# A change to a kernel

A Trainium2 kernel in raw Bass. Each change is traced through the code before it is run; then its result is given, and at the end why.

## The inputs

The reference program's inputs, by name, type and shape:

~~~text
x: float32 [64, 128, 128]
adj: float32 [64, 128, 128]
nodemask: float32 [64, 128]
L0_gnn_W: float32 [128, 128]
L0_gnn_a: float32 [4, 64]
L1_gnn_eps: float32 [1]
L1_gnn_W1: float32 [128, 256]
L1_gnn_b1: float32 [256]
L1_gnn_W2: float32 [256, 128]
L1_gnn_b2: float32 [128]
L2_gnn_weight: float32 [128, 128]
L2_gnn_bias: float32 [128]
L3_gnn_weight: float32 [5, 128, 128]
L3_gnn_w_ih: float32 [384, 128]
L3_gnn_w_hh: float32 [384, 128]
L3_gnn_b_ih: float32 [384]
L3_gnn_b_hh: float32 [384]
~~~

## The kernel

This version passes the check below. Parts that the changes do not touch are left out, as marked.

~~~python
from contextlib import ExitStack
import concourse.bass as bass
from concourse import mybir
from concourse.alu_op_type import AluOpType as ALU
ACT = mybir.ActivationFunctionType
AXIS = mybir.AxisListType
F32 = mybir.dt.float32
F16 = mybir.dt.float16
BF16 = mybir.dt.bfloat16
I32 = mybir.dt.int32
GRAPHS, NODES, DIM = 64, 128, 128
HEADS = 4
HEAD_DIM = DIM // HEADS
HIDDEN = 256
GRU_STEPS = 5
GATES = 3
GROUP = 4
GROUPS = GRAPHS // GROUP
COLS = GROUP * NODES
STREAMS = 4
ROUNDS = GROUPS // STREAMS
BANKS = 4
SLOTS = STREAMS * GRU_STEPS
LOOP_FROM = 2
EPS = 1e-5
SLOPE = 0.2
MASKED = -(2.0 ** 120)
LO_ROW = 32
SCALE_EXP = 12
SCORE_EXP = 7
LEAST = 2.0 ** -60
def mm(nc, out, lhsT, rhs, start=True, stop=True):
    return nc.tensor.matmul(out, lhsT, rhs, start=start, stop=stop)
def build(nc, io):
    with ExitStack() as ctx:
        def sb(name, shape, dt=F32):
            return ctx.enter_context(nc.sbuf_tensor(name, shape, dt))
# ... lines 38 to 40 left out
        t["h0T"] = sb("h0T", [128, GRAPHS, NODES])
        t["ident"] = sb("ident", [128, 128])
# ... lines 43 to 55 left out
        t["gru_w"] = sb("gru_w", [128, 2, GRU_STEPS + 1, GATES * DIM], F16)
        t["gates_b"] = sb("gates_b", [128, 9])
        t["mask"] = sb("mask", [128, GRAPHS])
        psum = ctx.enter_context(nc.psum_tensor("psum", [128, 2, BANKS, 512], F32))
        with ExitStack() as until_gru:
            gru = GruWeights(nc, io, t, psum, until_gru)
            prologue(nc, io, t, psum, gru)
            first_layers(nc, io, t, psum, gru)
        gru_layer(nc, io, t, psum)
B_R, B_Z, B_NZ, B_IN, B_HN, UNSCALE, N_UNSCALE, SCALE, E_UNSCALE = range(9)
def chain(eng, link):
    done = [0]
    def linked(ins):
        done[0] += 1
        ins.then_inc(link, 1)
        eng.wait_ge(link, done[0])
    return linked
def power_of_two(v, linked, largest, bits, exp, scale, unscale):
    linked(v.tensor_copy(bits[:, 0:1], largest.bitcast(I32)))
    linked(v.tensor_scalar(bits[:, 1:2], bits[:, 0:1], 0x7F800000, None, ALU.bitwise_and))
    linked(v.tensor_scalar(bits[:, 2:3], bits[:, 1:2], -1.0, float((254 + exp) << 23), ALU.mult, ALU.add))
    linked(v.tensor_scalar(bits[:, 3:4], bits[:, 1:2], float(-(exp << 23)), None, ALU.add))
    linked(v.tensor_copy(scale, bits[:, 2:3].bitcast(F32)))
    linked(v.tensor_copy(unscale, bits[:, 3:4].bitcast(F32)))
class GruWeights:
    def __init__(self, nc, io, t, psum, ctx):
        def sb(name, shape, dt=F32):
            return ctx.enter_context(nc.sbuf_tensor(name, shape, dt))
        def sem(name):
            return ctx.enter_context(nc.semaphore(name))
        self.nc, self.t = nc, t
        self.P = psum[:, :, :, :].rearrange("p s b c -> p (s b) c")
        self.gw = sb("gw", [128, GRU_STEPS, DIM])
        self.wi = sb("wi", [128, GATES, DIM])
        self.wh = sb("wh", [128, GATES, DIM])
        self.gwT = sb("gwT", [128, GRU_STEPS, DIM])
        self.wiT = sb("wiT", [128, GATES * DIM])
        self.bi = sb("bi", [128, GATES])
        self.bh = sb("bh", [128, GATES])
        self.nm = sb("nm", [64, 128])
        self.gf = sb("gf", [128, GRU_STEPS + 1, GATES * DIM])
        self.tops = sb("tops", [128, GRU_STEPS + 1])
        self.top = sb("top", [128, 1])
        self.top1 = sb("top1", [1, 2])
        self.bits = sb("bits", [128, 4], I32)
        self.ones = sb("ones", [1, 128])
        self.loaded = sem("later_weights_loaded")
        self.turned = sem("weights_transposed")
        self.kept = sem("transposes_kept")
        self.fused = sem("gru_weights_fused")
        self.fused_kept = sem("gru_weights_kept")
        self.maxed = sem("row_max_kept_gru")
        self.scale_step = sem("scale_pe_gru")
        self.link = sem("vector_link_gru")
        self.scaled = sem("gru_weights_scaled")
        self.loads = [
            (self.gw[:, :, :], io["L3_gnn_weight"].rearrange("l d e -> d l e")),
            (self.wi[:, :, :], io["L3_gnn_w_ih"].rearrange("(t c) e -> c t e", t=GATES)),
            (self.wh[:, :, :], io["L3_gnn_w_hh"].rearrange("(t c) e -> c t e", t=GATES)),
            (t["W1"][:, :], io["L1_gnn_W1"][:, :]),
            (t["W2"][:, :, :], io["L1_gnn_W2"].rearrange("(t k) d -> k t d", t=2)),
            (t["b2"][:, :], io["L1_gnn_b2"][:].partition_broadcast(128)),
            (t["W3"][:, :], io["L2_gnn_weight"][:, :]),
            (t["b3"][:, :], io["L2_gnn_bias"][:].partition_broadcast(128)),
            (self.nm[:, :], io["nodemask"][:, :]),
        ]
        self.columns = [
            (t["b1"][:, :], io["L1_gnn_b1"].rearrange("(t p) -> p t", t=2)),
            (self.bi[:, :], io["L3_gnn_b_ih"].rearrange("(t p) -> p t", t=GATES)),
            (self.bh[:, :], io["L3_gnn_b_hh"].rearrange("(t p) -> p t", t=GATES)),
        ]
        self.all_loaded = 16 * (len(self.loads) + len(self.columns))
        self.fused_banks = [0, 1, 2, 3, 6]
        self.small_bank = 6
    def turn(self, pe):
        P, ident = self.P, self.t["ident"]
        pe.wait_ge(self.loaded, self.all_loaded)
        sources = [self.gw[:, l, :] for l in range(GRU_STEPS)] + [self.wi[:, k, :] for k in range(GATES)] + \
                  [self.wh[:, k, :] for k in range(GATES)]
        for k, src in enumerate(sources):
            self.nc.tensor.transpose(P[:, k // 4, k % 4 * 128:(k % 4 + 1) * 128], src, ident[:, :])
        self.nc.tensor.transpose(P[:, 2, 384:384 + GRAPHS], self.nm[:, :], ident[0:64, 0:64]).then_inc(self.turned, 1)
    def keep(self, dve):
        v, P = self.nc.vector, self.P
        dve.wait_ge(self.turned, 1)
        v.tensor_copy(self.gwT[:, 0:4, :], P[:, 0, :].rearrange("p (l e) -> p l e", l=4))
        v.tensor_copy(self.gwT[:, 4, :], P[:, 1, 0:128])
        v.tensor_copy(self.wiT[:, :], P[:, 1, 128:512])
        v.tensor_copy(self.gf[:, GRU_STEPS, :], P[:, 2, 0:384])
        v.tensor_copy(self.t["mask"][:, :], P[:, 2, 384:384 + GRAPHS]).then_inc(self.kept, 1)
    def fuse(self, pe):
        pe.wait_ge(self.kept, 1)
        for l, bank in enumerate(self.fused_banks):
            mm(self.nc, self.P[:, bank, 0:GATES * DIM], self.gwT[:, l, :], self.wiT[:, :]).then_inc(self.fused, 1)
    def keep_fused(self, dve):
        v = self.nc.vector
        for l, bank in enumerate(self.fused_banks):
            dve.wait_ge(self.fused, l + 1)
            v.tensor_copy(self.gf[:, l, :], self.P[:, bank, 0:GATES * DIM]).then_inc(self.fused_kept, 1)
            v.tensor_reduce(self.tops[:, l:l + 1], self.P[:, bank, 0:GATES * DIM], AXIS.X, ALU.max,
                            apply_absolute_value=True)
        v.tensor_reduce(self.tops[:, GRU_STEPS:], self.gf[:, GRU_STEPS, :], AXIS.X, ALU.max,
                        apply_absolute_value=True).then_inc(self.maxed, 1)
        dve.wait_ge(self.maxed, 1)
        v.tensor_reduce(self.top[:, 0:1], self.tops[:, :], AXIS.X, ALU.max).then_inc(self.maxed, 1)
    def turn_max(self, pe):
        pe.wait_ge(self.maxed, 2)
        self.nc.tensor.transpose(self.P[0:1, self.small_bank, 0:128], self.top[:, 0:1], self.t["ident"][:, :])\
            .then_inc(self.scale_step, 1)
    def whole_max(self, dve):
        v = self.nc.vector
        dve.wait_ge(self.scale_step, 1)
        v.tensor_reduce(self.top1[:, 1:2], self.P[0:1, self.small_bank, 0:128], AXIS.X, ALU.max).then_inc(self.maxed, 1)
        dve.wait_ge(self.maxed, 3)
        v.tensor_scalar(self.top1[:, 0:1], self.top1[:, 1:2], LEAST, None, ALU.max).then_inc(self.maxed, 1)
    def spread_max(self, pe):
        pe.wait_ge(self.maxed, 4)
        mm(self.nc, self.P[:, self.small_bank, 256:257], self.ones[:, :], self.top1[:, 0:1]).then_inc(self.scale_step, 1)
    def scale(self, dve):
        v, gb, bi, bh, gf = self.nc.vector, self.t["gates_b"], self.bi, self.bh, self.gf
        gru_w, scale = self.t["gru_w"], self.t["gates_b"][:, SCALE:SCALE + 1]
        linked = chain(dve, self.link)
        linked(v.tensor_tensor(gb[:, B_R:B_Z + 1], bi[:, 0:2], bh[:, 0:2], ALU.add))
        linked(v.tensor_scalar(gb[:, B_NZ:B_NZ + 1], gb[:, B_Z:B_Z + 1], -1.0, None, ALU.mult))
        linked(v.tensor_copy(gb[:, B_IN:B_IN + 1], bi[:, 2:3]))
        dve.wait_ge(self.scale_step, 2)
        power_of_two(v, linked, self.P[:, self.small_bank, 256:257], self.bits, SCALE_EXP, scale,
                     gb[:, UNSCALE:UNSCALE + 1])
        linked(v.tensor_scalar(gb[:, N_UNSCALE:N_UNSCALE + 1], gb[:, UNSCALE:UNSCALE + 1], -1.0, None, ALU.mult))
        linked(v.tensor_scalar(gb[:, B_HN:B_HN + 1], bh[:, 2:3], scale, None, ALU.mult))
        dve.sem_inc(self.scaled, 1)
    def split(self, dve):
        v, gf, gru_w = self.nc.vector, self.gf, self.t["gru_w"]
        scale = self.t["gates_b"][:, SCALE:SCALE + 1]
        v.tensor_scalar(gru_w[:, 0, :, :], gf[:, :, :], scale, None, ALU.mult).then_inc(self.scaled, 1)
        dve.wait_ge(self.scaled, 2)
        v.scalar_tensor_tensor(gru_w[:, 1, :, :], gf[:, :, :], scale, gru_w[:, 0, :, :], ALU.mult, ALU.subtract)
def prologue(nc, io, t, psum, gru):
    with ExitStack() as ctx:
        def sb(name, shape, dt=F32):
            return ctx.enter_context(nc.sbuf_tensor(name, shape, dt))
        def sem(name):
            return ctx.enter_context(nc.semaphore(name))
# ... lines 199 to 213 left out
        P = psum[:, :, :, :].rearrange("p s b c -> p (s b) c")
# ... lines 215 to 221 left out
        @block.sync
        def _(sp):
            for out, in_ in loads:
                sp.dma_start(out, in_).then_inc(loaded, 16)
            for out, in_ in gru.loads:
                sp.dma_start(out, in_).then_inc(gru.loaded, 16)
            with nc.allow_non_contiguous_dma(reason="bias vectors of 256 or 384 numbers, one per partition"):
                for out, in_ in gru.columns:
                    sp.dma_start(out, in_).then_inc(gru.loaded, 16)
        @block.gpsimd
        def _(pool):
            pool.memset(ones[:, :], 1.0).then_inc(made, 1)
            for k, eye in enumerate((t["ident"], t["ident16"], t["identb"])):
                pool.memset(eye[:, :], 0.0).then_inc(glink, 1)
                pool.wait_ge(glink, k + 1)
                pool.affine_select(out=eye[:, :], in_=eye[:, :], compare_op=ALU.not_equal, fill=1.0, base=0,
                                   pattern=[[-1, 128]], channel_multiplier=1).then_inc(made, 1)
            links = 3
            for pick, row in ((t["pick_i"], 0), (t["pick_j"], HEADS)):
                pool.memset(pick[:, :, :], 0.0).then_inc(glink, 1)
                links += 1
                for part in (0, LO_ROW):
                    pool.wait_ge(glink, links)
                    pool.affine_select(out=pick[:, :, :], in_=pick[:, :, :], compare_op=ALU.not_equal, fill=1.0,
                                       base=-(row + part), pattern=[[-1, HEADS], [0, 128]],
                                       channel_multiplier=1).then_inc(glink, 1)
                    links += 1
        @block.tensor
        def _(pe):
            pe.wait_ge(made, 2)
            pe.wait_ge(maxed, 1)
            nc.tensor.transpose(P[0:1, 0, 0:128], top[:, 0:1], t["ident"][:, :]).then_inc(scale_step, 1)
            pe.wait_ge(maxed, 2)
            mm(nc, P[:, 1, 0:1], ones[:, :], top1[:, 0:1]).then_inc(scale_step, 1)
        @block.vector
        def _(dve):
            linked = chain(dve, link)
            v = nc.vector
            v.memset(t["score_w"][:, :], 0.0)
            dve.wait_ge(loaded, 16 * len(loads))
            linked(v.tensor_tensor(wa[:, 0, :], t["W0"][:, :], a1[:, :], ALU.mult))
            linked(v.tensor_tensor(wa[:, 1, :], t["W0"][:, :], a2[:, :], ALU.mult))
            linked(v.tensor_reduce(was[:, :, :], wa[:, :, :].rearrange("p k (h d) -> p k h d", h=HEADS), AXIS.X, ALU.add))
            v.tensor_reduce(top[:, 0:1], was[:, :, :].rearrange("p k h -> p (k h)"), AXIS.X, ALU.max,
                            apply_absolute_value=True).then_inc(maxed, 1)
            linked(v.tensor_scalar(eps[:, :], eps[:, :], 1.0, None, ALU.add))
            dve.wait_ge(made, 2)
            linked(v.tensor_scalar(t["self_eye"][:, :], t["ident"][:, :], eps[:, 0:1], None, ALU.mult))
            dve.wait_ge(scale_step, 1)
            linked(v.tensor_reduce(top1[:, 1:2], P[0:1, 0, 0:128], AXIS.X, ALU.max))
            v.tensor_scalar(top1[:, 0:1], top1[:, 1:2], LEAST, None, ALU.max).then_inc(maxed, 1)
            dve.wait_ge(scale_step, 2)
            power_of_two(v, linked, P[:, 1, 0:1], bits, SCORE_EXP, top[:, 0:1],
                         t["gates_b"][:, E_UNSCALE:E_UNSCALE + 1])
            for row in (0, LO_ROW):
                linked(v.tensor_scalar(t["score_w"][:, row:row + 2 * HEADS], was[:, :, :].rearrange("p k h -> p (k h)"),
                                       top[:, 0:1], None, ALU.mult))
def first_layers(nc, io, t, psum, gru):
    with ExitStack() as ctx:
        def one(name, shape, dt=F32):
            return ctx.enter_context(nc.sbuf_tensor(name, shape, dt))
        def two(name, shape, dt=F32):
            return [one(f"{name}{s}", shape, dt) for s in range(2)]
        def sem(name):
            return ctx.enter_context(nc.semaphore(name))
        LAYERS = range(4)
# ... lines 288 to 353 left out
        B_EDGE, B_TURN, B_SUM, B_HW = 4, 5, 6, 7
        P = psum[:, :, :, :].rearrange("p s b c -> p (s b) c")
        BACKS = 4
        class Group:
            def __init__(self, p, q, back):
                self.p, self.q, self.back = p, q, back
                self.number = p * 2 + (q - back)
                self.odd = (q - back) % 2
                self.count = p * 2 + (q - back + 1)
                self.loads = p * 16 + 16 * ((q - back) // 2 + 1)
                self.exists = not isinstance(p, int) or 0 <= self.number < GROUPS
                self.all = bass.ds(self.number * GROUP, GROUP)
            def graph(self, g):
                return self.number * GROUP + g
            def graph_count(self, g):
                return self.number * GROUP + (g + 1)
            def half_count(self, g):
                return self.number * 2 + (g // 2 + 1)
            def before(self, n):
                return Group(self.p, self.q, self.back + n)
        def xs(group):
            return t["x"][:, group.all, :]
        def flat(x):
            return x.rearrange("p g n -> p (g n)")
        def slots(eng, slot):
            def one_slot(p, q, number=None):
                def at(back):
                    group = Group(p, q, back)
                    return group if group.exists else None
                slot(at, number)
            for p in range(LOOP_FROM):
                for q in range(2):
                    one_slot(p, q, p * 2 + q)
            with eng.Fori(LOOP_FROM, GROUPS // 2) as p:
                for q in range(2):
                    one_slot(p, q)
            for q in range(BACKS - 1):
                one_slot(GROUPS // 2, q)
        def wait_users(eng, *users):
            for signal, group in users:
                if group.exists:
                    eng.wait_ge(signal, group.count)
                    return
        def apart(eng, name):
            def wait_apart(signal, count):
                eng.wait_ge(signal, count)
                eng.sem_inc(passed[name], 1)
            return wait_apart
        block = ctx.enter_context(nc.Block())
        @block.sync
        def _(sp):
            def load(p, first):
                for q in range(2):
                    group = Group(p, q, 0)
                    if not first:
                        sp.wait_ge(x_loaded[q], 16 * p)
                    sp.dma_start(xs(group), io["x"][group.all].rearrange("g n d -> n g d")).then_inc(x_loaded[q], 16)
                    if not first:
                        sp.wait_ge(adjT_psum, group.before(2).count)
                        sp.wait_ge(gone_ready, group.before(2).count)
                        sp.wait_ge(edges_ready, group.before(2).count)
                    sp.dma_start(adj[q][:, :, :], io["adj"][group.all].rearrange("g n m -> n g m"))\
                        .then_inc(adj_loaded[q], 16)
            load(0, True)
            with sp.Fori(1, GROUPS // 2) as p:
                load(p, False)
        @block.gpsimd
        def _(pool):
            wait_apart = apart(pool, "gpsimd")
            def add_self(group):
                pool.wait_ge(adjT_ready, group.count)
                if group.before(2).exists:
                    pool.wait_ge(z_psum[0], group.before(2).count)
                pool.tensor_tensor(adjT1[group.odd][:, :, :], adjT[group.odd][:, :, :],
                                   t["self_eye"][:, :].unsqueeze(1).to_broadcast([128, GROUP, 128]), ALU.add)\
                    .then_inc(adjT1_ready, 1)
            def bias(group, n, b):
                wait_apart(y_ready[n + 1], group.count)
                pool.tensor_tensor(xs(group), xs(group), b[:, :].unsqueeze(1).to_broadcast([128, GROUP, DIM]), ALU.add)\
                    .then_inc(biased[n], 1)
            def less_max(group, g):
                pool.wait_ge(max_done, group.graph_count(g))
                pool.tensor_tensor(prob[:, g, :, :], prob[:, g, :, :],
                                   top[:, g, :].unsqueeze(2).to_broadcast([128, HEADS, NODES]),
                                   ALU.subtract).then_inc(shifted, 1)
            def normalise(group, n):
                wait_apart(var_ready[n], group.count)
                if n == 0 and group.before(1).exists:
                    wait_apart(yT_psum, group.before(1).count)
                pool.tensor_tensor(y[n][:, :, :], xs(group), mean_var[n][:, :, 0:1].to_broadcast([128, GROUP, DIM]),
                                   ALU.subtract).then_inc(centred[n // 3], 1)
                pool.wait_ge(rstd_ready[n], group.count)
                pool.wait_ge(centred[n // 3], group.count)
                pool.tensor_tensor(y[n][:, :, :], y[n][:, :, :],
                                   rstd[n][:, :].unsqueeze(2).to_broadcast([128, GROUP, DIM]), ALU.mult)\
                    .then_inc(y_ready[n], 1)
            def slot(at, number):
                if at(2):
                    add_self(at(2))
                if at(3):
                    bias(at(3), 1, t["b3"])
                if at(0):
                    normalise(at(0), 0)
                if at(1):
                    less_max(at(1), 0)
                    less_max(at(1), 1)
                if at(2):
                    bias(at(2), 0, t["b2"])
                if at(1):
                    less_max(at(1), 2)
                    less_max(at(1), 3)
                if at(3):
                    normalise(at(3), 3)
            pool.memset(eps_col[:, :], EPS).then_inc(constants, 1)
            for s in range(2):
                pool.memset(hW[s][:, :, :, HEAD_DIM:], 1.0).then_inc(constants, 1)
            pool.wait_ge(constants, 3)
            pool.wait_ge(gru.loaded, gru.all_loaded)
            slots(pool, slot)
        @block.tensor
        def _(pe):
            def turn(bank, src):
                for g in range(GROUP):
                    last = nc.tensor.transpose(P[:, bank, g * 128:(g + 1) * 128], src[:, g, :], t["ident"][:, :])
# ... lines 478 to 512 left out
                    last = nc.tensor.transpose(P[:, g, h * 128:(h + 1) * 128], prob[:, g, h, :], t["ident"][:, :])
                last.then_inc(probT_psum, 1)
            def attend(group, g):
                pe.wait_ge(probT_dve if g % 2 else probT_act, group.half_count(g))
                pe.wait_ge(hW_ready, group.count)
                for h in range(HEADS):
# ... lines 519 to 551 left out
            def turn_y3(group):
                pe.wait_ge(y_ready[3], group.count)
                wait_users(pe, (x_added[0], group.before(-1)), (h0T_kept, group.before(1)))
                turn(B_TURN, y[3]).then_inc(h0T_psum, 1)
            def slot(at, number):
                if number == 0:
                    gru.turn(pe)
                    gru.fuse(pe)
                if number == 2:
                    pe.wait_ge(gru.scaled, 1)
                if at(1):
                    project(at(1))
                if at(3):
                    neighbours(at(3), 1, B_EDGE, adjT[at(3).odd], adjT_ready)
                if at(1):
                    scores(at(1), 0)
                    scores(at(1), 1)
                if at(3):
                    out_1(at(3))
                if at(1):
                    scores(at(1), 2)
                    scores(at(1), 3)
                    turn_adj(at(1))
                if at(0):
                    turn_y0(at(0))
                if at(2):
                    neighbours(at(2), 0, B_SUM, adjT1[at(2).odd], adjT1_ready)
                if at(0):
                    score_terms(at(0))
                if number == 0:
                    gru.turn_max(pe)
                    gru.spread_max(pe)
                if at(2):
                    hidden(at(2), 1, B_SUM)
                    hidden(at(2), 0, B_TURN)
                if at(1):
                    turn_prob(at(1), 0)
                    turn_prob(at(1), 1)
                if at(2):
                    out_0(at(2))
                if at(1):
                    attend(at(1), 0)
                    turn_prob(at(1), 2)
                    turn_prob(at(1), 3)
                    attend(at(1), 1)
                    attend(at(1), 2)
                    attend(at(1), 3)
                if at(3):
                    turn_y3(at(3))
            pe.wait_ge(constants, 3)
            slots(pe, slot)
        @block.scalar
        def _(act):
            a = nc.scalar
            wait_apart = apart(act, "scalar")
            def rstd_of(group, n):
                act.wait_ge(var_ready[n], group.count)
                a.activation(log_var[n][:, :], mean_var[n][:, :, 1], ACT.Ln, bias=eps_col[:, 0:1]).then_inc(log_done[n], 1)
                act.wait_ge(log_done[n], group.count)
                a.activation(rstd[n][:, :], log_var[n][:, :], ACT.Exp, scale=-0.5).then_inc(rstd_ready[n], 1)
            def normalise(group, n):
                wait_apart(shift_ready[n], group.count)
# ... lines 614 to 617 left out
            def keep_hT(group):
                act.wait_ge(yT_psum, group.count)
                if group.before(1).exists:
                    act.wait_ge(e_psum, group.before(1).count)
                    act.wait_ge(hW_psum, group.before(1).count)
                a.activation(hT[:, :], P[:, B_TURN, :], ACT.Relu).then_inc(hT_ready, 1)
            def keep_e(group):
                act.wait_ge(e_psum, group.count)
                if group.before(2).exists:
                    act.wait_ge(score_ready, group.before(2).graph_count(GROUP - 1))
                a.copy(e_parts[group.odd][:, :], P[:, B_EDGE, :]).then_inc(e_hi, 1)
            def keep_hW(group):
                act.wait_ge(hW_psum, group.count)
                if group.before(2).exists:
                    act.wait_ge(att_psum, group.before(2).count)
                a.copy(hW[group.odd][:, :, :, 0:HEAD_DIM],
                       P[:, B_HW, :].rearrange("p (g h d) -> p g h d", g=GROUP, h=HEADS)).then_inc(hW_ready, 1)
            def keep_adjT(group):
                act.wait_ge(adjT_psum, group.count)
                if group.before(2).exists:
                    act.wait_ge(z_psum[1], group.before(2).count)
                a.copy(flat(adjT[group.odd][:, :, :]), P[:, B_HW, :]).then_inc(adjT_ready, 1)
            def slope(group, g):
                act.wait_ge(score_ready, group.graph_count(g))
                a.activation(prob[:, g, :, :].rearrange("p h m -> p (h m)"), P[:, g, :], ACT.Copy, scale=SLOPE)\
                    .then_inc(sloped, 1)
            def exponential(group, g):
                act.wait_ge(shifted, group.graph_count(g))
                a.activation(prob[:, g, :, :], prob[:, g, :, :], ACT.Exp, scale=t["gates_b"][:, E_UNSCALE:E_UNSCALE + 1])\
                    .then_inc(exp_done, 1)
            def keep_probT(group, g):
                act.wait_ge(probT_psum, group.graph_count(g))
                a.copy(probT[:, g, :, :].rearrange("p h n -> p (h n)"), P[:, g, :]).then_inc(probT_act, 1)
            def keep_z(group, n, bank):
                act.wait_ge(z_psum[n], group.count)
                a.copy(flat(zT[n][:, :, :]), P[:, bank, :]).then_inc(z_ready[n], 1)
            def keep_hidden(group, k, bank):
                act.wait_ge(hid_psum[k], group.count)
                a.activation(hid[:, k, :], P[:, bank, :], ACT.Relu, bias=t["b1"][:, k:k + 1]).then_inc(hid_ready[k], 1)
            def slot(at, number):
                if at(1):
                    keep_hW(at(1))
                if at(0):
                    rstd_of(at(0), 0)
                if at(3):
                    keep_z(at(3), 1, B_EDGE)
                if at(1):
                    slope(at(1), 0)
                if at(2):
                    rstd_of(at(2), 1)
                if at(1):
                    slope(at(1), 1)
                if at(2):
                    normalise(at(2), 1)
                if at(1):
                    slope(at(1), 2)
                if at(0):
                    keep_hT(at(0))
                if at(2):
                    keep_z(at(2), 0, B_SUM)
                if at(1):
                    slope(at(1), 3)
                    exponential(at(1), 0)
                    exponential(at(1), 1)
                if at(2):
                    keep_hidden(at(2), 1, B_SUM)
                    keep_hidden(at(2), 0, B_TURN)
                if at(0):
                    keep_e(at(0))
                if at(3):
                    rstd_of(at(3), 3)
                if at(1):
                    keep_probT(at(1), 0)
                    exponential(at(1), 2)
                    exponential(at(1), 3)
                    keep_probT(at(1), 2)
                    keep_adjT(at(1))
                if at(2):
                    rstd_of(at(2), 2)
                    normalise(at(2), 2)
                if at(3):
                    keep_h0T(at(3))
# ... lines 700 to 703 left out
            act.preload_act_table_set("natural_log_exp_and_others")
            act.wait_ge(constants, 3)
            act.wait_ge(gru.loaded, gru.all_loaded)
            slots(act, slot)
        @block.vector
        def _(dve):
            v = nc.vector
            wait_apart = apart(dve, "vector")
            def moments(group, n, signal, count):
                wait_apart(signal, count)
# ... lines 714 to 750 left out
            def divide(group):
# ... lines 752 to 755 left out
                v.tensor_tensor(att[:, :, :, :], sums[:, :, :, 0:HEAD_DIM],
                                rsum[:, :, :].unsqueeze(3).to_broadcast([128, GROUP, HEADS, HEAD_DIM]),
                                ALU.mult).then_inc(att_done, 1)
            def add_attended(group):
                dve.wait_ge(att_done, group.count)
                v.tensor_tensor(xs(group), xs(group), att[:, :, :, :].rearrange("p g h d -> p g (h d)"), ALU.add)\
                    .then_inc(x_attended, 1)
            def add_out(group, n, bank):
                dve.wait_ge(out_psum[n], group.count)
                dve.wait_ge(biased[n], group.count)
                v.tensor_tensor(xs(group), P[:, bank, :].rearrange("p (g d) -> p g d", g=GROUP), xs(group), ALU.add)\
                    .then_inc(x_added[n], 1)
            def slot(at, number):
                if number == 0:
                    gru.keep(dve)
                elif number == 2:
                    gru.scale(dve)
                elif number == 3:
                    gru.split(dve)
                if at(3):
                    moments(at(3), 2, x_added[0], at(3).count)
                if at(2):
                    keep_probT(at(2), 3)
                if at(3):
                    shift_of(at(3), 2)
                if at(0):
                    moments(at(0), 0, x_loaded[at(0).odd], at(0).loads)
                if at(2):
                    divide(at(2))
                    add_attended(at(2))
                    moments(at(2), 1, x_attended, at(2).count)
                if at(1):
                    leaky(at(1), 0)
                if at(2):
                    shift_of(at(2), 1)
                if at(0):
                    find_gone(at(0))
                if at(1):
                    leaky(at(1), 1)
                if at(3):
                    add_out(at(3), 1, B_EDGE)
                if at(1):
                    row_max(at(1), 0)
                    row_max(at(1), 1)
                    leaky(at(1), 2)
                    row_max(at(1), 2)
                    leaky(at(1), 3)
                if at(3):
                    moments(at(3), 3, x_added[1], at(3).count)
                if at(1):
                    row_max(at(1), 3)
                    find_edges(at(1))
                if number == 0:
                    gru.keep_fused(dve)
                if at(0):
                    keep_e_lo(at(0))
                if number == 0:
                    gru.whole_max(dve)
                if at(1):
                    keep_probT(at(1), 1)
                if at(2):
                    add_out(at(2), 0, B_TURN)
            slots(dve, slot)
def gru_layer(nc, io, t, psum):
    with ExitStack() as ctx:
        def each(name, shape, dt=F32):
            return [ctx.enter_context(nc.sbuf_tensor(f"{name}{s}", shape, dt)) for s in range(STREAMS)]
        def sem(name):
            return ctx.enter_context(nc.semaphore(name))
# ... lines 825 to 832 left out
        new = each("new", [128, COLS])
        final = each("final", [128, GROUP, NODES])
        out = each("out", [128, GROUP, DIM])
        hi_ready = sem("hi_ready")
# ... lines 837 to 853 left out
        mixed = sem("mixed")
        h_ready = sem("h_ready")
        passed = {e: sem(f"{e}_passed_gru") for e in ("vector", "gpsimd")}
        final_kept = sem("final_kept")
        back_psum = sem("back_psum")
        out_ready = sem("out_ready")
        stored = [sem(f"stored{s}") for s in range(STREAMS)]
        R, Z, N, T = range(BANKS)
        gb = t["gates_b"]
        def col(i):
            return gb[:, i:i + 1]
        class Slot:
            def __init__(self, p, i, s, back):
                self.now = (p, i, s)
                self.count = p * SLOTS + i * STREAMS + (s - back + 1)
                self.exists = not (isinstance(p, int) and isinstance(i, int)) or 0 < self.count <= SLOTS * ROUNDS
                if s < back:
                    s += STREAMS
                    if isinstance(i, int) and i == 0:
                        p, i = p - 1, GRU_STEPS
                    i = i - 1
                self.p, self.step, self.s = p, i, s - back
                self.bank = [psum[:, self.s % 2, b, :] for b in range(BANKS)]
                self.graph = p * (STREAMS * GROUP) + self.s * GROUP
        def group_count(p, s):
            return p * STREAMS + (s + 1)
        def group(p, s):
            return bass.ds(p * (STREAMS * GROUP) + s * GROUP, GROUP)
        def state(slot):
            return t["h0T"][:, group(slot.p, slot.s), :]
        def by_graph(x):
            return x.rearrange("p (g n) -> p g n", g=GROUP)
        def slots(eng, slot):
            def one_slot(p, i, s, ended):
                def at(back):
                    found = Slot(p, i, s, back)
                    return found if found.exists else None
                slot(at, s, ended)
            def one_step(p, i, ended=None):
                for s in range(STREAMS):
                    one_slot(p, i, s, ended)
            one_step(0, 0)
            with eng.Fori(1, GRU_STEPS) as i:
                one_step(0, i)
            with eng.Fori(1, ROUNDS) as p:
                one_step(p, 0)
                one_step(p, 1, ended=p - 1)
                with eng.Fori(2, GRU_STEPS) as i:
                    one_step(p, i)
            one_step(ROUNDS, 0, ended=ROUNDS - 1)
        block = ctx.enter_context(nc.Block())
        @block.tensor
        def _(pe):
            def gate(bank, which, step, parts, start=False, stop=False):
                for n, (w, m) in enumerate([(0, 0), (1, 0), (0, 1)]):
                    last = mm(nc, bank, t["gru_w"][:, w, step, which * DIM:(which + 1) * DIM], parts[:, m, :],
                              start and n == 0, stop and n == 2)
                return last
            def turn_parts(now, two_before):
                turn = now.bank[T].bitcast(F16).rearrange("p (m g c) -> p m g c", m=2, g=GROUP)
                if two_before:
                    pe.wait_ge(summed, two_before.count)
                pe.wait_ge(hi_ready, now.count)
                for m in range(2):
                    if m == 1:
                        pe.wait_ge(lo_ready, now.count)
                    for g in range(GROUP):
                        last = nc.tensor.transpose(turn[:, m, g, :], hp[now.s][:, m, g * 128:(g + 1) * 128],
                                                   t["ident16"][:, :])
                last.then_inc(turned, 1)
            def neighbours(now):
                pe.wait_ge(nodes_ready, now.count)
                for g in range(GROUP):
                    for m in range(2):
                        last = mm(nc, now.bank[T][:, g * 128:(g + 1) * 128], hn[now.s][:, m, g, :],
                                  t["edges"][:, now.graph + g, :], m == 0, m == 1)
                last.then_inc(t_psum, 1)
            def back(p, s, two_before):
                pe.wait_ge(final_kept, group_count(p, s))
                if two_before:
                    pe.wait_ge(gated, two_before.count)
                else:
                    pe.wait_ge(out_ready, group_count(p, s - 2))
                for g in range(GROUP):
                    last = nc.tensor.transpose(psum[:, s % 2, N, g * 128:(g + 1) * 128],
                                               final[s][:, g, :], t["ident"][:, :])
                last.then_inc(back_psum, 1)
            def slot(at, s, ended):
                two_before = at(2)
                if at(0):
                    turn_parts(at(0), two_before)
                if at(1):
                    pe.wait_ge(t_lo, at(1).count)
                    gate(at(1).bank[R], 0, at(1).step, tp[at(1).s], stop=True).then_inc(r_psum, 1)
                    gate(at(1).bank[T], 2, at(1).step, tp[at(1).s], start=True, stop=True).then_inc(n_psum, 1)
                if ended is not None:
                    back(ended, s, two_before)
                if at(0):
                    if two_before:
                        pe.wait_ge(zc_ready, two_before.count)
                    gate(at(0).bank[Z], 1, GRU_STEPS, hp[s], start=True)
                    neighbours(at(0))
                if at(1):
                    gate(at(1).bank[Z], 1, at(1).step, tp[at(1).s], stop=True).then_inc(z_psum, 1)
                if at(0):
                    if two_before:
                        pe.wait_ge(r_ready, two_before.count)
                    gate(at(0).bank[R], 0, GRU_STEPS, hp[s], start=True)
                    if ended is not None:
                        pe.wait_ge(out_ready, group_count(ended, s))
                    gate(at(0).bank[N], 2, GRU_STEPS, hp[s], start=True, stop=True).then_inc(h_share, 1)
            slots(pe, slot)
        @block.scalar
        def _(act):
            a = nc.scalar
            def keep_final(p, s):
                act.wait_ge(h_ready, p * SLOTS + (SLOTS + s + 1))
                a.copy(final[s][:, :, :], t["h0T"][:, group(p, s), :]).then_inc(final_kept, 1)
            def slot(at, s, ended):
                if ended is not None and s == 0:
                    keep_final(ended, 0)
                if at(0):
                    act.wait_ge(t_psum, at(0).count)
                    a.copy(tp[s][:, 0, :], at(0).bank[T]).then_inc(t_hi, 1)
                if at(1):
                    one = at(1)
                    act.wait_ge(z_psum, one.count)
                    a.activation(z[one.s][:, :], one.bank[Z], ACT.Sigmoid, bias=col(B_Z), scale=col(UNSCALE))\
                        .then_inc(z_ready, 1)
                    a.activation(zc[one.s][:, :], one.bank[Z], ACT.Sigmoid, bias=col(B_NZ), scale=col(N_UNSCALE))\
                        .then_inc(zc_ready, 1)
                    act.wait_ge(summed, one.count)
                    a.activation(cand[one.s][:, :], new[one.s][:, :], ACT.Tanh, bias=col(B_IN), scale=col(UNSCALE))\
                        .then_inc(cand_ready, 1)
                if ended is not None and s + 1 < STREAMS:
                    keep_final(ended, s + 1)
                if at(0):
                    act.wait_ge(r_psum, at(0).count)
                    a.activation(r[s][:, :], at(0).bank[R], ACT.Sigmoid, bias=col(B_R), scale=col(UNSCALE))\
                        .then_inc(r_ready, 1)
            act.preload_act_table_set("sigmoid_and_others")
            slots(act, slot)
        @block.gpsimd
        def _(pool):
            def slot(at, s, ended):
                if at(0):
                    now = at(0)
                    pool.wait_ge(z_ready, now.count)
                    pool.sem_inc(passed["gpsimd"], 1)
                    pool.tensor_tensor(by_graph(zh[s][:, :]), by_graph(z[s][:, :]), state(now), ALU.mult)\
                        .then_inc(zh_ready, 1)
                    pool.wait_ge(mixed, now.count)
                    pool.wait_ge(zh_ready, now.count)
                    pool.sem_inc(passed["gpsimd"], 1)
                    pool.tensor_tensor(state(now), by_graph(cand[s][:, :]), by_graph(zh[s][:, :]), ALU.add)\
                        .then_inc(h_ready, 1)
            pool.sem_inc(h_ready, STREAMS)
            slots(pool, slot)
        @block.vector
        def _(dve):
            v = nc.vector
            def finish(p, s):
                dve.wait_ge(back_psum, group_count(p, s))
                dve.wait_ge(stored[s], 16 * p + 16)
                for g in range(GROUP):
                    graph = p * (STREAMS * GROUP) + (s * GROUP + g)
                    last = v.scalar_tensor_tensor(out[s][:, g, :], psum[:, s % 2, N, g * 128:(g + 1) * 128],
                                                  t["mask"][:, bass.ds(graph, 1)], t["x"][:, graph, :],
                                                  ALU.mult, ALU.add)
                last.then_inc(out_ready, 1)
            def slot(at, s, ended):
                if at(0):
                    dve.wait_ge(h_ready, at(0).count)
                    dve.sem_inc(passed["vector"], 1)
                    v.tensor_copy(by_graph(hp[s][:, 0, :]), state(at(0))).then_inc(hi_ready, 1)
                if at(2):
                    two = at(2)
                    dve.wait_ge(gated, two.count)
                    dve.wait_ge(n_psum, two.count)
                    v.tensor_tensor(new[two.s][:, :], two.bank[T], r[two.s][:, :], ALU.add).then_inc(summed, 1)
                if at(0):
                    dve.wait_ge(hi_ready, at(0).count)
                    v.tensor_tensor(by_graph(hp[s][:, 1, :]), state(at(0)), by_graph(hp[s][:, 0, :]), ALU.subtract)\
                        .then_inc(lo_ready, 1)
                if at(1):
                    one = at(1)
                    dve.wait_ge(t_hi, one.count)
                    v.tensor_tensor(tp[one.s][:, 1, :], one.bank[T], tp[one.s][:, 0, :], ALU.subtract).then_inc(t_lo, 1)
                if at(0):
                    dve.wait_ge(turned, at(0).count)
                    v.tensor_copy(hn[s][:, :, :, :].rearrange("p m g c -> p (m g c)"), at(0).bank[T].bitcast(F16))\
                        .then_inc(nodes_ready, 1)
                if at(2):
                    two = at(2)
                    dve.wait_ge(cand_ready, two.count)
                    dve.wait_ge(zc_ready, two.count)
                    v.tensor_tensor(cand[two.s][:, :], cand[two.s][:, :], zc[two.s][:, :], ALU.mult).then_inc(mixed, 1)
                if at(1):
                    one = at(1)
                    dve.wait_ge(r_ready, one.count)
                    dve.wait_ge(h_share, one.count)
                    v.scalar_tensor_tensor(r[one.s][:, :], one.bank[N], col(B_HN), r[one.s][:, :], ALU.add, ALU.mult)\
                        .then_inc(gated, 1)
                if ended is not None:
                    finish(ended, s)
            for s in range(STREAMS):
                dve.sem_inc(stored[s], 16)
            slots(dve, slot)
        @block.sync
        def _(sp):
            with sp.Fori(0, ROUNDS) as p:
                for s in range(STREAMS):
                    sp.wait_ge(out_ready, group_count(p, s))
                    sp.dma_start(io["out"][group(p, s)].rearrange("g n d -> n g d"), out[s][:, :, :])\
                        .then_inc(stored[s], 16)
            for s in range(STREAMS):
                sp.wait_ge(stored[s], 16 * ROUNDS + 16)
NAMES = ["x", "adj", "nodemask", "L0_gnn_W", "L0_gnn_a", "L1_gnn_eps", "L1_gnn_W1", "L1_gnn_b1", "L1_gnn_W2",
         "L1_gnn_b2", "L2_gnn_weight", "L2_gnn_bias", "L3_gnn_weight", "L3_gnn_w_ih", "L3_gnn_w_hh", "L3_gnn_b_ih",
         "L3_gnn_b_hh"]
def kernel(**inputs):
    import numpy as np
    import concourse.bacc as bacc
    from concourse.bass_utils import run_bass_kernel_spmd
    nc = bacc.Bacc("TRN2", target_bir_lowering=False, num_devices=1)
    arrays, io = {}, {}
    for name in NAMES:
        a = np.ascontiguousarray(inputs[name])
        arrays[f"in_{name}"] = a
        io[name] = nc.dram_tensor(f"in_{name}", a.shape, mybir.dt.from_np(a.dtype), kind="ExternalInput").ap()
    io["out"] = nc.dram_tensor("out_x", (GRAPHS, NODES, DIM), F32, kind="ExternalOutput").ap()
    build(nc, io)
    got = run_bass_kernel_spmd(nc, [arrays], core_ids=[0])
    return got.results[0]["out_x"]
~~~

## The check

Each version is built for the chip and then run in the instruction-level simulator with its race detector on. The run must end, and the outputs must be finite and agree with the reference within bounds. A version can fail by a data race, a semaphore race, a deadlock, NaN or inf, wrong values, a read of memory that it has not written, or a refusal by the build. The simulator fills memory that was never written with NaN and refuses most reads of bytes that still belong to an earlier tile. The race detector takes semaphore waits and drains, with what follows from them, as order. Queue order serves between TensorE's matmuls and transposes, except in the row-tile case below; on another engine it does not order a compute instruction's write after an earlier compute instruction's read, whatever the distance. It also counts as data races, when nothing orders them, two engines on one PSUM bank and 32-partition quadrant, reads included; two matmuls from different row tiles of one tiling mode into one bank and quadrant; and two Pool instructions in which different Q7 cores both read or both write the same 16 partitions, the cores being counted from each operand's start partition. A wait on an engine's compute instruction covers its earlier compute instructions. Most reads of SBUF or PSUM bytes last written under another tensor's name are refused, padding included.

## Change 1, to the kernel above

~~~diff
--- before.py
+++ after.py
@@ -172,8 +172,8 @@
         pe.wait_ge(self.maxed, 4)
         mm(self.nc, self.P[:, self.small_bank, 256:257], self.ones[:, :], self.top1[:, 0:1]).then_inc(self.scale_step, 1)
     def scale(self, dve):
-        v, gb, bi, bh, gf = self.nc.vector, self.t["gates_b"], self.bi, self.bh, self.gf
-        gru_w, scale = self.t["gru_w"], self.t["gates_b"][:, SCALE:SCALE + 1]
+        v, gb, bi, bh = self.nc.vector, self.t["gates_b"], self.bi, self.bh
+        scale = gb[:, SCALE:SCALE + 1]
         linked = chain(dve, self.link)
         linked(v.tensor_tensor(gb[:, B_R:B_Z + 1], bi[:, 0:2], bh[:, 0:2], ALU.add))
         linked(v.tensor_scalar(gb[:, B_NZ:B_NZ + 1], gb[:, B_Z:B_Z + 1], -1.0, None, ALU.mult))
@@ -875,8 +875,13 @@
                 self.p, self.step, self.s = p, i, s - back
                 self.bank = [psum[:, self.s % 2, b, :] for b in range(BANKS)]
                 self.graph = p * (STREAMS * GROUP) + self.s * GROUP
-        def group_count(p, s):
-            return p * STREAMS + (s + 1)
+        class Ended:
+            def __init__(self, p, i, buffer):
+                self.buffer = buffer
+                self.count = p * STREAMS + i - STREAMS
+                self.h_count = p * SLOTS + i
+                self.first = p * (STREAMS * GROUP) + i * GROUP - (STREAMS + 1) * GROUP
+                self.to_store = p * (16 * STREAMS) + i * 16 - 16 * STREAMS
         def group(p, s):
             return bass.ds(p * (STREAMS * GROUP) + s * GROUP, GROUP)
         def state(slot):
@@ -884,23 +889,29 @@
         def by_graph(x):
             return x.rearrange("p (g n) -> p g n", g=GROUP)
         def slots(eng, slot):
-            def one_slot(p, i, s, ended):
+            def one_slot(p, i, s, copied=(), ended=None):
                 def at(back):
                     found = Slot(p, i, s, back)
                     return found if found.exists else None
-                slot(at, s, ended)
-            def one_step(p, i, ended=None):
+                slot(at, s, copied, ended)
+            def first_step(p):
                 for s in range(STREAMS):
-                    one_slot(p, i, s, ended)
-            one_step(0, 0)
+                    one_slot(p, 0, s)
+            first_step(0)
             with eng.Fori(1, GRU_STEPS) as i:
-                one_step(0, i)
+                for s in range(STREAMS):
+                    one_slot(0, i, s)
             with eng.Fori(1, ROUNDS) as p:
-                one_step(p, 0)
-                one_step(p, 1, ended=p - 1)
-                with eng.Fori(2, GRU_STEPS) as i:
-                    one_step(p, i)
-            one_step(ROUNDS, 0, ended=ROUNDS - 1)
+                first_step(p)
+                with eng.Fori(1, GRU_STEPS) as i:
+                    group = Ended(p, i, 0)
+                    one_slot(p, i, 0, copied=[group])
+                    one_slot(p, i, 1, ended=group)
+                    one_slot(p, i, 2)
+                    one_slot(p, i, 3)
+            last = [Ended(ROUNDS, s + 1, s) for s in range(STREAMS)]
+            for s in range(STREAMS):
+                one_slot(ROUNDS, 0, s, copied=last[:2] if s == 0 else last[s + 1:s + 2], ended=last[s])
         block = ctx.enter_context(nc.Block())
         @block.tensor
         def _(pe):
@@ -928,17 +939,17 @@
                         last = mm(nc, now.bank[T][:, g * 128:(g + 1) * 128], hn[now.s][:, m, g, :],
                                   t["edges"][:, now.graph + g, :], m == 0, m == 1)
                 last.then_inc(t_psum, 1)
-            def back(p, s, two_before):
-                pe.wait_ge(final_kept, group_count(p, s))
+            def back(group, s, two_before):
+                pe.wait_ge(final_kept, group.count)
                 if two_before:
                     pe.wait_ge(gated, two_before.count)
                 else:
-                    pe.wait_ge(out_ready, group_count(p, s - 2))
+                    pe.wait_ge(out_ready, group.count - 2)
                 for g in range(GROUP):
                     last = nc.tensor.transpose(psum[:, s % 2, N, g * 128:(g + 1) * 128],
-                                               final[s][:, g, :], t["ident"][:, :])
+                                               final[group.buffer][:, g, :], t["ident"][:, :])
                 last.then_inc(back_psum, 1)
-            def slot(at, s, ended):
+            def slot(at, s, copied, ended):
                 two_before = at(2)
                 if at(0):
                     turn_parts(at(0), two_before)
@@ -960,18 +971,19 @@
                         pe.wait_ge(r_ready, two_before.count)
                     gate(at(0).bank[R], 0, GRU_STEPS, hp[s], start=True)
                     if ended is not None:
-                        pe.wait_ge(out_ready, group_count(ended, s))
+                        pe.wait_ge(out_ready, ended.count)
                     gate(at(0).bank[N], 2, GRU_STEPS, hp[s], start=True, stop=True).then_inc(h_share, 1)
             slots(pe, slot)
         @block.scalar
         def _(act):
             a = nc.scalar
-            def keep_final(p, s):
-                act.wait_ge(h_ready, p * SLOTS + (SLOTS + s + 1))
-                a.copy(final[s][:, :, :], t["h0T"][:, group(p, s), :]).then_inc(final_kept, 1)
-            def slot(at, s, ended):
-                if ended is not None and s == 0:
-                    keep_final(ended, 0)
+            def keep_final(group):
+                act.wait_ge(h_ready, group.h_count)
+                a.copy(final[group.buffer][:, :, :], t["h0T"][:, bass.ds(group.first, GROUP), :])\
+                    .then_inc(final_kept, 1)
+            def slot(at, s, copied, ended):
+                if ended in copied:
+                    keep_final(ended)
                 if at(0):
                     act.wait_ge(t_psum, at(0).count)
                     a.copy(tp[s][:, 0, :], at(0).bank[T]).then_inc(t_hi, 1)
@@ -985,8 +997,9 @@
                     act.wait_ge(summed, one.count)
                     a.activation(cand[one.s][:, :], new[one.s][:, :], ACT.Tanh, bias=col(B_IN), scale=col(UNSCALE))\
                         .then_inc(cand_ready, 1)
-                if ended is not None and s + 1 < STREAMS:
-                    keep_final(ended, s + 1)
+                for group in copied:
+                    if group is not ended:
+                        keep_final(group)
                 if at(0):
                     act.wait_ge(r_psum, at(0).count)
                     a.activation(r[s][:, :], at(0).bank[R], ACT.Sigmoid, bias=col(B_R), scale=col(UNSCALE))\
@@ -995,7 +1008,7 @@
             slots(act, slot)
         @block.gpsimd
         def _(pool):
-            def slot(at, s, ended):
+            def slot(at, s, copied, ended):
                 if at(0):
                     now = at(0)
                     pool.wait_ge(z_ready, now.count)
@@ -1012,16 +1025,16 @@
         @block.vector
         def _(dve):
             v = nc.vector
-            def finish(p, s):
-                dve.wait_ge(back_psum, group_count(p, s))
-                dve.wait_ge(stored[s], 16 * p + 16)
+            def finish(group, s):
+                dve.wait_ge(back_psum, group.count)
+                if group.buffer == 0:
+                    dve.wait_ge(stored[0], group.to_store)
                 for g in range(GROUP):
-                    graph = p * (STREAMS * GROUP) + (s * GROUP + g)
-                    last = v.scalar_tensor_tensor(out[s][:, g, :], psum[:, s % 2, N, g * 128:(g + 1) * 128],
-                                                  t["mask"][:, bass.ds(graph, 1)], t["x"][:, graph, :],
-                                                  ALU.mult, ALU.add)
+                    last = v.scalar_tensor_tensor(out[group.buffer][:, g, :], psum[:, s % 2, N, g * 128:(g + 1) * 128],
+                                                  t["mask"][:, bass.ds(group.first + g, 1)],
+                                                  t["x"][:, group.first + g, :], ALU.mult, ALU.add)
                 last.then_inc(out_ready, 1)
-            def slot(at, s, ended):
+            def slot(at, s, copied, ended):
                 if at(0):
                     dve.wait_ge(h_ready, at(0).count)
                     dve.sem_inc(passed["vector"], 1)
@@ -1056,18 +1069,22 @@
                         .then_inc(gated, 1)
                 if ended is not None:
                     finish(ended, s)
-            for s in range(STREAMS):
-                dve.sem_inc(stored[s], 16)
+            dve.sem_inc(stored[0], 16)
             slots(dve, slot)
         @block.sync
         def _(sp):
-            with sp.Fori(0, ROUNDS) as p:
-                for s in range(STREAMS):
-                    sp.wait_ge(out_ready, group_count(p, s))
-                    sp.dma_start(io["out"][group(p, s)].rearrange("g n d -> n g d"), out[s][:, :, :])\
-                        .then_inc(stored[s], 16)
+            def store(number, s):
+                sp.wait_ge(out_ready, number + 1)
+                sp.dma_start(io["out"][bass.ds(number * GROUP, GROUP)].rearrange("g n d -> n g d"), out[s][:, :, :])\
+                    .then_inc(stored[s], 16)
+            early = GROUPS - STREAMS
+            with sp.Fori(0, early) as number:
+                store(number, 0)
             for s in range(STREAMS):
-                sp.wait_ge(stored[s], 16 * ROUNDS + 16)
+                store(early + s, s)
+            sp.wait_ge(stored[0], 16 + 16 * (early + 1))
+            for s in range(1, STREAMS):
+                sp.wait_ge(stored[s], 16)
 NAMES = ["x", "adj", "nodemask", "L0_gnn_W", "L0_gnn_a", "L1_gnn_eps", "L1_gnn_W1", "L1_gnn_b1", "L1_gnn_W2",
          "L1_gnn_b2", "L2_gnn_weight", "L2_gnn_bias", "L3_gnn_weight", "L3_gnn_w_ih", "L3_gnn_w_hh", "L3_gnn_b_ih",
          "L3_gnn_b_hh"]
~~~

### Trace

1. The diff, hunk by hunk.
 - `scale`: the unused `gf` and `gru_w` are dropped; `scale = gb[:, SCALE:SCALE + 1]`.
 - `group_count` becomes class `Ended`, with fields `buffer`, `count`, `h_count`, `first`, `to_store`.
 - `slots`: rounds 1 to 3 become `first_step(p)` plus one `Fori(1, GRU_STEPS)`; the tail uses the list `last`.
 - PE `back`: waits use `group.count`, the source is `final[group.buffer]`; its slot signature and its `out_ready` wait change.
 - ScalarE `keep_final`: `h_count`, `first`, and the placement through `copied`.
 - GpSimd: signature only.
 - VectorE `finish`: only buffer 0 waits on `stored[0]`; `mask` and `x` are indexed by `first + g`; one initial `sem_inc`.
 - SP: 12 stores from `out[0]`, then four stores from `out[0..3]`, then final waits.

2. `scale`. `self.t["gates_b"]` is the same object as `gb`, and no printed line of `scale` reads the two dropped names. `split` has its own definitions. Closed.

3. Do the `Ended` fields match the old numbers? For p=1, i=1: count 4+1-4=1, h_count 21, first 16+4-20=0, to_store 64+16-64=16. For p=2, i=3: count 7, h_count 43, first 24, to_store 112. For p=3, i=4: count 12, h_count 64, first 44, to_store 192. The tail `Ended(4, s+1, s)` gives counts 13..16, h_count 81..84, first 48..60. Group number count-1 starts at graph 4*(count-1): 0, 24, 44, 48, all equal. The largest graph index is 60+3=63, in range.

4. Is h_count the right version of the state? `h_ready` starts at 4. Stream s in step 4 of round 0 is slot 17+s, so it brings the value to 21+s, and i=1 asks for 21. In the tail, stream 3 is slot 80, giving 84, as asked. Each round has its own range of `h0T`, so nothing later overwrites the range that `keep_final` reads.

5. `Slot` with symbolic p and i from 1. In slot 0, at(1) gives s=3, step i-1; at i=1 that is step 0 of the same p, which is right. at(2) gives s=2, step i-1. In `first_step(p)`, i=0 is an integer, so s < back yields p-1 and step 4. The tail has Slot(4,0,0,1).count=80, existing, and at(0).count=81, absent. The slot sequence is still 1..80, then four tail slots. The local `group` in `slots` does not touch the `group` that `state` closes over. In the ScalarE slot the loop variable `group` is local as well.

6. Does each group get copied exactly once, before `back`? In the loop's slot 0, `ended` is None and copied=[group], so the first test is false and the later loop copies. Slot 1 has copied=() and an ended group: no copy, one `back`. In the tail, s=0 copies last[0] at the start and last[1] later; s=1 copies last[2]; s=2 copies last[3]; s=3 has an empty slice. `final_kept` runs 1..16 in order, matching PE's waits.

7. `final[0]` is now reused every step. Can ScalarE overwrite it while PE still reads it? PE reads it in `back` in slot 1 of step i. ScalarE's next write comes in slot 0 of step i+1, after `act.wait_ge(t_psum, at(0).count)`. That increment sits on a PE instruction issued after `back`, and the check counts a wait as covering earlier instructions. The tail write of last[0] precedes its slot's waits, but the last reader is in slot 78, and ScalarE has already met `t_psum` 79 and 80. The order holds there too.

8. PSUM bank N, half 1. In slot c (s=1), PE waits `gated` for c-2, which is s=3 on the same half. VectorE's read of the bank is therefore over, and PE's own earlier write is in queue order. After the transposes, VectorE waits `back_psum` and reads; PE waits `out_ready >= ended.count` before the gate matmuls write N. ScalarE never touches N. The neighbouring `gated` for c-1 reads half 0. The next `back` comes four slots later, after that `out_ready`.
 In the tail, s=0 uses half 0 and waits gated 79; s=1 uses half 1 and waits gated 80. s=2 waits out_ready 15-2=13 and s=3 waits 14, the previous readers of their halves. No two engines meet in one bank.

9. Could this cadence make a cycle? Take c = 20p+4i+2, a = c-1. PE in slot c issues `r_psum(a)` and `n_psum(a)`, then waits `final_kept`. ScalarE in slot a must pass `summed(a-1)`, which VectorE issues in slot c after h_ready(c), gated(a-1), n_psum(a-1). Those need PE's slot a and older work. `keep_final` needs slot 20p+i-4; at p=1, i=1 that is 17 against a=25, long issued. Then `r_psum(a)` is already there.
 VectorE reaches `finish` after `cand_ready(a-1)`, `r_ready(a)`, `h_share(a)`, and all come from before PE's `out_ready` wait. Its `turned(c)` is likewise issued at the head of PE's slot c. PE's `zc_ready(a-1)` comes from ScalarE's slot a, ahead of `keep_final`.
 Tail: `h_ready` 84 needs mixed(80), issued by VectorE in tail slot s=1; ScalarE asks at s=2. `cand_ready(80)` comes from ScalarE's s=0 slot, where the wait in front, 81, needs mixed(77), issued in slot 79. No cycle.

10. `out[0]` and `stored[0]`. Start value 16. Group n waits 16n, which is 16 plus n-1 stores. Group 1 waits 16, group 2 waits 32, group 12 waits 192, group 13 waits 208 = 16+12*16. The Trainium skill warns that two DMAs in flight sharing one semaphore can satisfy a wait by mixed increments. Store n is issued only after out_ready n, and that finish waited for store n-1 completely, so only one is in flight on `stored[0]`. VectorE's initial increment precedes every out_ready.

11. Are the dropped waits on `stored[1..3]` needed? Each of these buffers is written once, by tail groups 14, 15 and 16, with no earlier store to read it. SP stores number 13 from out[1], 14 from out[2], 15 from out[3], after out_ready 14, 15, 16. Final waits: 16+16*13=224 for `stored[0]`, 16 for the others, where one DMA gives 16. All are reachable and exact.

12. Operand legality. `finish` still has one PSUM tensor, a `[128,1]` scalar in SBUF and `x` in SBUF; only the offset now has two loop variables, of the same linear kind as `Slot.count`. `bass.ds` of an integer in the tail is also what a static `graph` gave before. `mask` and `x` are written in earlier blocks, and `final[0]` by ScalarE before each `back`. No allocation grows.

13. Weighing: no fault was met. The riskiest new access is the reuse of the single `final[0]` every four slots, closed by `act.wait_ge(t_psum, at(0).count)`; next is `out[0]`, closed by `dve.wait_ge(stored[0], group.to_store)`. A remaining doubt is how the builder handles two-variable offsets. The version is expected to pass.

Verdict before the run: it passes the check (chance of passing: 88 in 100).

### Result

The version passed the check.

## Why change 1 passed

A near version deadlocked:

~~~text
DeadlockException: Deadlock detected!
simulate(): machine quiescent with 12 timeline(s) still parked — deadlock:
  Core 0: PE waits for ACT, ACT waits for PE.
  The program has branches, so an instruction said to be still to come may never run.
  Core 0: PE is stuck at I-3804 (EventSemaphore, just before kernel.py:949): final_kept (Sem212) is 12 and must be >= 13. ACT I-4047 (TensorCopy, kernel.py:982) would add 1, but comes 3 instructions after I-4042, where ACT is stuck; 3 more instructions would add to it.
[cut]
~~~

From that version to this one:

~~~diff
--- before.py
+++ after.py
@@ -983,4 +983,6 @@
                     .then_inc(final_kept, 1)
             def slot(at, s, copied, ended):
+                if ended in copied:
+                    keep_final(ended)
                 if at(0):
                     act.wait_ge(t_psum, at(0).count)
@@ -997,5 +999,6 @@
                         .then_inc(cand_ready, 1)
                 for group in copied:
-                    keep_final(group)
+                    if group is not ended:
+                        keep_final(group)
                 if at(0):
                     act.wait_ge(r_psum, at(0).count)
~~~

The easiest place to break was the tail's first slot. PE's `slot` there runs `back(ended, s, two_before)`, which waits `final_kept` 13, before it issues the gate matmul carrying `z_psum` 80. ScalarE waits `z_psum` 80 in its `at(1)` part.

So the copy of `last[0]` must precede that part, and `if ended in copied: keep_final(ended)` at the head of the slot puts it there. Its own wait, `h_ready` 81, needs the initial 4 from `pool.sem_inc(h_ready, STREAMS)` and 77 more, which earlier slots supply.

The near version lacked that line and ran every `keep_final` after the `at(1)` part. Its message fits: PE has `final_kept` at 12 and needs 13, and the copy that would add 1 comes after the instruction where ACT is stuck. The stuck wait is likely the one on `z_psum`; the message does not name its semaphore.

Loop groups do not need the line: the copy is in slot 0 and `back` in slot 1, so the `z_psum` wait ahead of that copy is on a signal from PE's slot 0, which PE gives before it waits for the copy. `last[1]` to `last[3]` are likewise copied one tail slot ahead. The deciding rule comes from the code: each engine meets its waits in queue order, so a copy that PE awaits cannot sit behind a signal PE gives later.

On a chip. No chip run of this version is shown, and a pass in the simulator leaves that open.

The trace in hindsight. The forecast was right. Steps 6 and 9 come nearest: they place `last[0]` at the start of its slot and find its `h_ready` 81 satisfied. Neither names the cycle that placement prevents, `final_kept` 13 against `z_psum` 80.

Step 8, "The next `back` comes four slots later", is not general: it is eight slots across a round boundary (20p+18 to 20p+26) and three into the tail (78 to 81). Step 13, "every four slots", is false for `final[0]` across a round boundary, where the copies are eight slots apart (20p+17 to 20p+25). Step 7 has the same slip: "reused every step" and "ScalarE's next write comes in slot 0 of step i+1" fail after step 4, since step 0 makes no copy and the next one is in step 1 of the next round or in the tail. The quoted waits still cover these cases. The pass settles, for the build and simulator, step 13's doubt about two-variable offsets. No step rested on left-out lines.

To carry over. When a copy is moved within a software-pipelined slot, list the waits ahead of it on its engine and check that none of their signals is issued after the consumer's own wait for the copy, by the consumer or by another engine that itself waits behind it. Do this separately for tail slots where copy and consumer share a slot.
